# A change to a kernel

A Trainium2 kernel in raw Bass. Each change is traced through the code before it is run; then its result is given, and at the end why.

## The inputs

The reference program's inputs, by name, type and shape:

~~~text
x: float32 [32, 64, 256]
ctx_1024: float32 [32, 1601, 256]
L0_xattn_Wq: float32 [256, 256]
L0_xattn_Wk: float32 [256, 256]
L0_xattn_Wv: float32 [256, 256]
L0_attn_Wq: float32 [256, 64]
L0_attn_Wk: float32 [256, 64]
L0_attn_Wv: float32 [256, 256]
L0_ffn_w1: float32 [1024, 256]
L0_ffn_conv_w: float32 [1024, 1, 3]
L0_ffn_conv_b: float32 [1024]
L0_ffn_w2: float32 [256, 1024]
L1_xattn_W_kv: float32 [256, 512]
L1_xattn_W_q: float32 [256, 256]
L1_xattn_W_proj: float32 [256, 256]
L1_xattn_b_proj: float32 [256]
L1_attn_Wq: float32 [16, 16, 16]
L1_attn_Wk: float32 [16, 16, 16]
L1_attn_Wv: float32 [16, 16, 16]
L1_attn_W_O: float32 [256, 256]
L1_ffn_router_w: float32 [8, 256]
L1_ffn_gate_w: float32 [8, 1024, 256]
L1_ffn_up_w: float32 [8, 1024, 256]
L1_ffn_down_w: float32 [8, 256, 1024]
~~~

## The kernel

This version passes the check below. Parts that the changes do not touch are left out, as marked.

~~~python
from contextlib import ExitStack
import concourse.bass as bass
from concourse import mybir
ALU = mybir.AluOpType
ACT = mybir.ActivationFunctionType
F32 = mybir.dt.float32
F32R = mybir.dt.float32r
I32 = mybir.dt.int32
BF16 = mybir.dt.bfloat16
AX = mybir.AxisListType.X
P = 128
B, S, D = 32, 64, 256
NK = 1601
NKP = NK + 1
TILES = B * S // P
KT = D // P
KEY_TILES = -(-NK // P)
LAST_KEYS = NK - (KEY_TILES - 1) * P
HEADS, HD = 16, 16
PAIRS = HEADS // 2
HPT = P // HD
HID = 1024
HT = HID // P
EXPERTS = 8
CHUNK = 512
CHUNKS = B * S // CHUNK
TPC = CHUNK // P
BPC = CHUNK // S
# ... lines 29 to 32 left out
SUBS = SLOT_TILE // P
SLOT_TILES = (2 * B * S - EXPERTS) // SLOT_TILE + EXPERTS
UNITS = 2 * SLOT_TILES
# ... lines 36 to 41 stand in the diff
KEY_CHUNKS = [(c, min(512, NK - c)) for c in range(0, NK, 512)]
HALF = NKP // 2 + NKP // 2 % 2
# ... lines 44 to 46 left out
MAX_UNITS = 2 * PAIRS
K_PIECES = [("k", o, c) for o in range(KT) for c in range(len(PROJ_CHUNKS))]
V_PIECES = [("v", t, min(t + 2, KEY_TILES)) for t in range(0, KEY_TILES, 2)]
PIECES = K_PIECES + V_PIECES
PIECE_AFTER = (0, 2, 3, 4, 5, 7, 9, 10, 12, 13, 15)
CTX_STEPS = (1, 2, 6, 7)
# ... lines 53 to 62 stand in the diff
    def __init__(self, **per):
        self.base, self.done, self.trip, self.per = 0, 0, None, per
        self.rate = 0
    def up(self, n=1):
        self.done += n
        return self.now()
    def now(self, less=0):
        fixed = self.base + self.done - less
        return fixed if self.trip is None else self.trip * self.rate + fixed
    def enter(self, phase, trip, first=0):
        self.rate = self.per.get(phase, 0)
        self.base, self.done, self.trip = self.base + self.done - first * self.rate, 0, trip
    def leave(self, phase, trips, first=0):
        assert self.done == self.rate, (phase, self.done, self.rate)
        self.base, self.done, self.trip = self.base + (first + trips) * self.rate, 0, None
def build(nc, io, out):
    ctx = ExitStack()
    with ctx:
        def sb(name, shape, dt=F32):
            return ctx.enter_context(nc.sbuf_tensor(name, shape, dt))
# ... lines 83 to 86 left out
        ones = sb("ones", [P, P])
        neghalf = sb("neghalf", [P, 1])
        eps = sb("eps", [P, 1])
        carrier_g = sb("carrier_g", [P, HT])
        carrier_v = sb("carrier_v", [P, 1])
        rank = sb("rank", [P, EXPERTS])
# ... lines 93 to 96 left out
        w = {n: sb("w_" + n, [P, KT, width]) for n, width in WEIGHTS.items() if n not in A_WEIGHTS}
        stat = sb("stat", [P, 6])
        mv = sb("mv", [P, 2])
        rstd = sb("rstd", [P, 2])
# ... lines 101 to 107 stand in the diff
        shift = sb("shift", [P, HEADS * S // 2], BF16)
# ... lines 109 to 114 stand in the diff
        phase_m, sb_m = scope()
        unit_raw = [sb_m(f"unit_raw{n}", [P, UW]) for n in range(RAWS)]
# ... lines 117 to 127 left out
        tot_et = sb_m("tot_et", [P, EXPERTS, TILES])
        seg = sb_m("seg", [P, EXPERTS, TILES])
# ... lines 130 to 135 left out
        past = sb_m("past", [P, EXPERTS + 1, SLOT_TILES])
        chosen = sb_m("chosen", [P, EXPERTS, SLOT_TILES])
# ... lines 138 to 140 left out
        spans = sb_m("spans", [P, 3 * EXPERTS])
        rt = sb_m("rt", [P, 5 * TILES * EXPERTS])
# ... lines 143 to 147 left out
        phase_m.close()
        phase_b, sb_b = scope()
# ... lines 150 to 160 stand in the diff
        q_lo = sb_b("q_lo", [P, KT, P])
        wkv_hi = sb_b("wkv_hi", [P, KT, 2 * D], F32R)
        wkv_lo = sb_b("wkv_lo", [P, KT, 2 * D], F32R)
# ... lines 164 to 170 stand in the diff
        work = sb("work", [P, 2, KT * NKP])
        hq_buf = sb("hq_buf", [P, 2048])
        identb = sb("identb", [P, P], BF16)
        big = sb("big", [P, 4096])
        w_a = {n: sb("w_" + n, [P, KT, width]) for n, width in WEIGHTS.items() if n in A_WEIGHTS}
# ... lines 176 to 191 left out
        def bank(n, width=512, rows=slice(0, P), at=0):
            return PS[rows, 512 * n + at:512 * n + at + width]
# ... lines 194 to 208 left out
        hq = hq_buf[:, :].bitcast(BF16).rearrange("p (j t) -> p j t", j=HT)
# ... lines 210 to 214 left out
        hpad = [work[:, 0, 600 * n:600 * n + BPC * (S + 2)].rearrange("p (b t) -> p b t", b=BPC) for n in range(3)]
# ... lines 216 to 220 left out
        s4 = [sideB[:, 768 + 512 * n:1280 + 512 * n].rearrange("p (h t) -> p h t", h=HPQ) for n in range(2)]
        skbd = [sideB[:, 1792 + 512 * n:2304 + 512 * n].rearrange("p (h t) -> p h t", h=HPQ) for n in range(2)]
        v4 = sideB[:, 2816:3072]
# ... lines 224 to 229 stand in the diff
        s4_inv = [small[:, 60 + 4 * n:64 + 4 * n] for n in range(2)]
        logits, rp, ro1, ro2, rc = (rt[:, P * n:P * n + P].rearrange("p (t e) -> p t e", e=EXPERTS) for n in range(5))
# ... lines 232 to 234 left out
        S_ = {n: sem(n) for n in """
            first_in weights_in consts_ready ctxT_in ctxN_in ctxB_in wkv_in out_stored
            vec_step pool_step ln_var ln_rstd xn_ready xn_ps xnT_ready xs_ready xs_ps xsT_ready
            fold_ps fold_ready tern_sum tern_ps
            qk_ps qk_ready scores_ps nmax_ready probsA_ready pT_ps pT_ready av_ps att_ready attT_ps attT_ready outA_ps x_done
            qkv_ps qkv_ready ss_ps snmax_ready sp_ready spT_ps spT_ready so_ps
# ... lines 241 to 247 stand in the diff
            xgT_ps xg_hi_ready xg_lo_ready wide_hi wide_lo down_hi down_lo
            g_ps u_ps silu_g_ready hidden_ready h_hi_ready h_lo_ready down_ps eo_ready added
# ... lines 250 to 257 left out
        first_loads = [
            (wqT_raw, io["w_xqT"]), (wkT_raw, io["w_xkT"]), (wv_raw, io["w_xv"]),
            (x[:, :, :], io["x"]), (w1_raw, io["w1T"]), (w2_raw, io["w2T"])]
        loads = [(w[n][:, :, :], io["w_" + n]) for n in WEIGHTS] + [
            (wo[:, :, :], io["w_o"]), (bias_p[:, :], io["b_p"]), (convw[:, :, :], io["conv_w"]), (convb[:, :], io["conv_b"])]
# ... lines 263 to 269 left out
        def _(sp):
            for dst, src in first_loads:
                sp.dma_start(dst, src).then_inc(s.first_in, 16)
            def pair_of(src, i):
                return src[bass.ds(2 * i, 2), :, :].rearrange("b p n -> p b n")
            sp.dma_start(ctxT[:, :, :], pair_of(io["ctxT"], 0)).then_inc(s.ctxT_in, 16)
            for dst, src in loads:
                sp.dma_start(dst, src).then_inc(s.weights_in, 16)
            sp.wait_ge(s.fold_ps, 2)
            nkeys = ctxN[:, :, :, :].rearrange("p b t n -> p b (t n)")
            sp.dma_start(nkeys, pair_of(io["ctxN"], 0)).then_inc(s.ctxN_in, 16)
            with sp.Fori(1, TILES) as i:
                sp.wait_ge(s.scores_ps, i)
                sp.dma_start(ctxT[:, :, :], pair_of(io["ctxT"], i)).then_inc(s.ctxT_in, 16)
# ... lines 284 to 289 stand in the diff
                sp.dma_start(ctx_raw[:, :], io["ctxT"][0, :, a * NKP:(a + 1) * NKP]).then_inc(s.ctxB_in, 16)
                if not a:
                    sp.wait_ge(s.x_done, XDONE_F)
                    sp.dma_start(wkv_raw, io["w_kv"]).then_inc(s.wkv_in, 16)
            sp.wait_ge(s.ids_ready, 4)
            for k in range(SUBS):
                sp.dma_start(slots_d.rearrange("(i s p) c -> s p i c", s=SUBS, p=P)[k],
                             pad_rows[:, k, None, :].broadcast_to([P, SLOT_TILES, ROW])).then_inc(s.pads_in, 16)
            with sp.Fori(1, B) as n:
                for a in range(KT):
                    sp.wait_ge(s.ctx_lo_ready, n * (KT * CTX_PARTS) + a * CTX_PARTS)
                    sp.dma_start(ctx_raw[:, :], io["ctxT"][bass.ds(n, 1), :, a * NKP:(a + 1) * NKP].rearrange("b p n -> (b p) n"))\
                      .then_inc(s.ctxB_in, 16)
            sp.wait_ge(s.x_done, XDONE_B)
            sp.dma_start(sum_d[0:B * S, :].rearrange("(p t) d -> p t d", p=P), x[:, :, :]).then_inc(s.sum_in, 16)
            def load_tile(i):
                if i >= TOKEN_BUFS:
                    sp.wait_ge(s.xgT_ps, i - TOKEN_BUFS + 1)
                    sp.wait_ge(s.added, 16 * SUBS * (i - TOKEN_BUFS + 1))
                sp.dma_start(xg[i % TOKEN_BUFS][:, :, :], slots_d[i * SLOT_TILE:(i + 1) * SLOT_TILE, :].rearrange("(s p) c -> p s c", p=P))\
                  .then_inc((s.tile0_in, s.tile1_in, s.tile2_in)[i % TOKEN_BUFS], 16)
            def load_unit(u, first):
                if u >= RAWS:
                    sp.wait_ge(s.wide_lo, u - RAWS + 1)
                    sp.wait_ge(s.down_lo, u - RAWS + 1)
                sp.dma_start(unit_raw[u % RAWS][:, :], io["experts"][bass.ds(first + u % 2, 1), :, :].rearrange("e p n -> (e p) n"))\
                  .then_inc((s.raw0_in, s.raw1_in, s.raw2_in)[u % RAWS], 16)
            sp.wait_ge(s.experts_ready, 1)
# ... lines 318 to 329 left out
            sp.wait_ge(s.added, 16 * SUBS * SLOT_TILES)
            sp.dma_start(out.rearrange("p t d -> (p t) d"), sum_d[0:B * S, :]).then_inc(s.out_stored, 16)
            sp.wait_ge(s.out_stored, 16)
        @block.gpsimd
        def _(g):
            step = Tally(A=2, F=1, B=2)
            var = Tally(A=2, F=TPC, B=2)
            g.memset(ident[:, :], 0.0).then_inc(s.consts_ready, 1)
            g.memset(ones[:, :], 1.0).then_inc(s.consts_ready, 1)
            g.memset(onesb[:, :], 1.0).then_inc(s.consts_ready, 1)
            g.memset(head_of[:, :], 1.0).then_inc(s.consts_ready, 1)
            g.memset(causal[:, :], 0.0).then_inc(s.consts_ready, 1)
            g.memset(neghalf[:, :], -0.5).then_inc(s.consts_ready, 1)
            g.memset(eps[:, :], EPS).then_inc(s.consts_ready, 1)
            g.memset(shift[:, :], 0.0).then_inc(s.consts_ready, 1)
            g.memset(m8[:, :, :], 0.0).then_inc(s.consts_ready, 1)
            for e in range(EXPERTS):
                g.memset(rank[:, e:e + 1], float(EXPERTS - e)).then_inc(s.consts_ready, 1)
            g.wait_ge(s.consts_ready, 17)
            g.affine_select(out=ident[:, :], in_=ident[:, :], compare_op=ALU.not_equal, fill=1.0, base=0,
                            pattern=[[-1, P]], channel_multiplier=1).then_inc(s.consts_ready, 1)
            g.affine_select(out=head_of[:, :], in_=head_of[:, :], compare_op=ALU.is_ge, fill=0.0, base=0,
                            pattern=[[-HD, HPT]], channel_multiplier=1).then_inc(s.consts_ready, 1)
            g.affine_select(out=causal[:, :], in_=causal[:, :], compare_op=ALU.is_ge, fill=MASKED, base=0,
                            pattern=[[-1, P]], channel_multiplier=1).then_inc(s.consts_ready, 1)
            g.wait_ge(s.consts_ready, 20)
            g.affine_select(out=head_of[:, :], in_=head_of[:, :], compare_op=ALU.is_ge, fill=0.0, base=HD - 1,
                            pattern=[[HD, HPT]], channel_multiplier=-1).then_inc(s.consts_ready, 1)
# ... lines 358 to 363 stand in the diff
            g.affine_select(out=below[:, :], in_=below[:, :], compare_op=ALU.is_gt, fill=0.0, base=0,
                            pattern=[[1, P]], channel_multiplier=-1).then_inc(s.ids_ready, 1)
            g.iota(pad_rows[:, :, D:ROW].bitcast(I32), pattern=[[P, SUBS], [0, ROW - D]], base=B * S, channel_multiplier=1)\
             .then_inc(s.ids_ready, 1)
            def rsqrt(mv=mv, rstd=rstd):
                g.wait_ge(s.ln_var, var.up())
                g.tensor_tensor(rstd[:, 0:1], mv[:, 1:2], eps[:, :], ALU.add).then_inc(s.pool_step, 1)
                g.wait_ge(s.pool_step, step.up())
                g.tensor_tensor(rstd[:, 1:2], rstd[:, 0:1], neghalf[:, :], ALU.pow).then_inc(s.ln_rstd, 1)
            def rsqrt_tiles(mv, rstd, tiles):
                g.wait_ge(s.ln_var, var.up(tiles))
                g.tensor_tensor(rstd[:, 0, :], mv[:, :, 1], eps[:, 0:1].broadcast_to([P, tiles]), ALU.add).then_inc(s.pool_step, 1)
                g.wait_ge(s.pool_step, step.up())
# ... lines 377 to 438 left out
            def spread_keys(q):
# ... lines 440 to 442 left out
                g.tensor_tensor(skbd[q % 2], skT[:, a, None, :].broadcast_to([P, HPQ, P]),
                                head_of[:, h:h + HPQ, None].broadcast_to([P, HPQ, P]), ALU.mult).then_inc(s.skbd_ready, 1)
            def pool_pair(first, last):
                if not first:
                    g.wait_ge(s.sc_ps, scp.now())
# ... lines 448 to 458 left out
                if not last:
# ... lines 460 to 464 left out
                if not last:
# ... lines 466 to 471 left out
                    split_queries()
                    g.wait_ge(s.sc_ps, scp.now() + KEY_TILES)
# ... lines 474 to 479 stand in the diff
                split_ctx(part)
            split_keys(0)
# ... lines 482 to 506 left out
            g.memset(past[:, EXPERTS:EXPERTS + 1, :], 0.0).then_inc(s.ids_ready, 1)
# ... lines 508 to 514 left out
            def add_tile(i):
# ... lines 516 to 520 left out
                for k in range(SUBS):
                    g.indirect_dma_start(sum_d[:, :], bass.IndirectOffsetOnAxis(ap=xg[i % TOKEN_BUFS][:, k, D:D + 1].bitcast(I32), axis=0),
                                         scaled[i % 2][:, k, :], None, compute_op=ALU.add).then_inc(s.added, 16)
            for i in range(SLOT_TILES):
                add_tile(i)
        @block.scalar
        def _(act):
# ... lines 528 to 534 stand in the diff
            def enter(phase, i, first=0):
                for t in T.values():
                    t.enter(phase, i, first)
# ... lines 538 to 540 left out
            def copy_xnT(at=0):
                act.wait_ge(s.xn_ps, T["xn_ps"].up())
                act.copy(xnT[:, :, :].rearrange("p k t -> p (k t)"), bank(at, 256)).then_inc(s.xnT_ready, 1)
            act.wait_ge(s.consts_ready, NCONST)
            act.copy(identb[:, :], ident[:, :]).then_inc(s.consts_ready, 1)
            act.wait_ge(s.fold_ps, 1)
            act.copy(fold[:, :, :].rearrange("p k n -> p (k n)"), bank(0)).then_inc(s.fold_ready, 1)
            act.wait_ge(s.fold_ps, 2)
            act.copy(vout[:, :, :].rearrange("p k n -> p (k n)"), bank(1)).then_inc(s.fold_ready, 1)
            def copy_qkT():
                act.wait_ge(s.qk_ps, T["qk_ps"].up())
                act.copy(qkT.rearrange("p k t -> p (k t)"), bank(0, 256, at=256)).then_inc(s.qk_ready, 1)
            def copy_xsT():
                act.wait_ge(s.xs_ps, T["xs_ps"].up())
                act.copy(xsT.rearrange("p k t -> p (k t)"), bank(1, 256)).then_inc(s.xsT_ready, 1)
            def copy_qkv():
                act.wait_ge(s.qkv_ps, T["qkv"].up())
                act.copy(qk_s, bank(1, 256, slice(0, 64), 256)).then_inc(s.qkv_ready, 1)
                act.copy(v_s, bank(2, 256)).then_inc(s.qkv_ready, 1)
# ... lines 560 to 595 left out
            with act.Fori(0, CHUNKS) as c:
# ... lines 597 to 602 left out
                act.copy(rowscale, bank(1)).then_inc(s.rows_ready, 1)
# ... lines 604 to 607 left out
                act.copy(rowscale, bank(5)).then_inc(s.rows_ready, 1)
            leave("F", CHUNKS)
            def evac(piece, n):
                act.wait_ge(s.proj_ps, T["proj"].up())
                at = 6 - pieces_evac[0] % 2
                pieces_evac[0] += 1
                kind, a, b = piece
                if kind == "k":
                    c, width = PROJ_CHUNKS[b]
                    p = pieces_evac[0] - 1
                    if p >= 2:
                        act.wait_ge(s.k_lo_ready, T["k_lo"].now() + p - 1)
# ... lines 620 to 628 stand in the diff
                if half == 0:
                    act.wait_ge(s.ctxB_in, T["ctx"].up(16))
                act.copy(ctx_hi[:, a, cols], ctx_raw[:, cols]).then_inc(s.ctx_hi_ready, 1)
            pieces_evac = [0]
            def finish(g):
                if g == 2:
                    copy_xnT(7)
                if g == 3:
                    act.wait_ge(s.sqkv_ps, T["sqkv"].up())
                    act.copy(sqT.rearrange("p k t -> p (k t)"), bank(7, 256)).then_inc(s.sqkv_ready, 1)
                    act.copy(skT.rearrange("p k t -> p (k t)"), bank(7, 256, at=256)).then_inc(s.sqkv_ready, 1)
                    act.copy(v4, bank(6, 256)).then_inc(s.sqkv_ready, 1)
                if g in (5, 7, 9, 11):
                    n = (g - 5) // 2 % 2
                    act.wait_ge(s.s4_masked, T["s4"].up())
                    for k in range(HPQ):
                        act.activation(s4[n][:, k, :], s4[n][:, k, :], ACT.Exp, bias=s4_nmax[n][:, k:k + 1], scale=HD ** -0.5,
                                       accum_out=s4_sum[n][:, k:k + 1]).then_inc(s.p4_ready, 1)
                if g in (6, 8, 10, 12):
                    act.wait_ge(s.p4T_ps, T["p4T"].up())
                    act.copy(p4T.rearrange("p h t -> p (h t)"), bank(7)).then_inc(s.p4T_ready, 1)
            def prepare(g):
                if g == 19:
                    copy_xnT(7)
                if g == 20:
                    act.wait_ge(s.qB_ps, T["qB"].up())
# ... lines 655 to 673 stand in the diff
                            finish(g)
                        if not last:
                            if g == 20:
                                act.wait_ge(s.qbd_lo_ready, T["qbd"].up())
                                T["qbd"].up()
# ... lines 679 to 686 stand in the diff
            prepare(20)
            for part in range(KT * CTX_PARTS):
                round_ctx(part)
            pieces_evac[0] = 0
            for piece in PIECES:
                evac(piece, 0)
# ... lines 693 to 696 left out
            with act.Fori(1, TILES - 1) as i:
                enter("B", i, 1)
# ... lines 699 to 704 stand in the diff
                for n in range(TPC):
                    act.wait_ge(s.xn_ps, T["xn_ps"].up())
                    act.copy(xnT_m[n][:, :, :].rearrange("p k t -> p (k t)"), bank(n, D)).then_inc(s.xnT_ready, 1)
            act.wait_ge(s.rexp_in, 1)
            act.activation(rp, logits, ACT.Exp).then_inc(s.rexp_out, 1)
            def round_wide(u):
# ... lines 711 to 713 left out
                act.copy(unit_hi[u % 2][:, 0:UP_GATE], unit_raw[u % RAWS][:, 0:UP_GATE]).then_inc(s.wide_hi, 1)
            def round_down(u):
                if u >= 2:
                    act.wait_ge(s.down_ps, u - 1)
                act.copy(unit_hi[u % 2][:, UP_GATE:UW], unit_raw[u % RAWS][:, UP_GATE:UW]).then_inc(s.down_hi, 1)
            def round_x(i):
# ... lines 720 to 722 left out
                act.copy(xT_hi[i % 2][:, :, :].rearrange("p k t -> p (k t)"), bank(6)).then_inc(s.xg_hi_ready, 1)
# ... lines 724 to 728 left out
            def round_hidden(m):
# ... lines 730 to 733 left out
                act.copy(h_hi[u % 2][:, 2 * pair:2 * pair + 2, :], hidden[m % 2][:, :, :]).then_inc(s.h_hi_ready, 1)
# ... lines 735 to 751 left out
        def _(pe):
            names = dict(xn=dict(A=1, B=2, M=TPC), xnT=dict(A=1, B=2, M=TPC), xs=dict(A=1), xsT=dict(A=1), qk=dict(A=1), probsA=dict(A=1), pT=dict(A=4),
                         att=dict(A=1), attT=dict(A=1), qkv=dict(A=2), sp=dict(A=1), spT=dict(A=1),
# ... lines 755 to 761 stand in the diff
            def enter(phase, i, first=0):
                for t in T.values():
# ... lines 764 to 913 left out
            def project(piece, n):
# ... lines 915 to 918 left out
                if p >= 2 and p - 2 < len(K_PIECES):
                    pe.wait_ge(s.k_hi_ready, T["k_sb"].now() + p - 1)
                elif p >= 2:
                    pe.wait_ge(s.v_ready, T["v_sb"].now() + p - 1 - len(K_PIECES))
# ... lines 923 to 939 left out
            def maxima(n, u):
                pair, half = divmod(u, 2)
                if u >= 2:
                    pe.wait_ge(s.mx_red, T["mx"].now() + u - 1)
# ... lines 944 to 947 left out
                                   start=True, stop=True)
                mm.then_inc(s.mx_ps, 1)
# ... lines 950 to 975 stand in the diff
                if g == 3:
                    pe.wait_ge(s.v_ready, T["v_sb"].now())
                    pe.wait_ge(s.xnT_ready, T["xnT"].up())
                    for n, m in enumerate(("hq", "hk")):
                        for a in range(KT):
                            pe.matmul(bank(7, P, at=(2 * n + a) * P), w[m][:, a, :], xnT[:, a, :], start=True, stop=True)
                    for a in range(KT):
                        mm = pe.matmul(bank(6, P, at=a * P), xnT[:, a, :], w["hv"][:, a, :], start=True, stop=True)
                    mm.then_inc(s.sqkv_ps, 1)
                if g in (4, 6, 8, 10):
                    q = (g - 4) // 2
                    if q == 0:
                        pe.wait_ge(s.k_lo_ready, T["k_sb"].now())
                        pe.wait_ge(s.sqkv_ready, T["sqkv"].up(3))
                    else:
                        pe.wait_ge(s.s4_masked, T["s4_masked"].up())
                    pe.wait_ge(s.skbd_ready, T["skbd"].up())
                    pe.matmul(bank(6), sqT[:, q // 2, :], skbd[q % 2].rearrange("p h t -> p (h t)"), start=True, stop=True)\
                      .then_inc(s.s4_ps, 1)
                if g in (6, 8, 10, 12):
                    q = (g - 6) // 2
                    pe.wait_ge(s.p4_ready, T["p4"].up(HPQ))
# ... lines 998 to 1145 left out
            def down(u):
# ... lines 1147 to 1151 left out
                for n in range(SUBS):
                    if not half and i:
                        pe.wait_ge(s.eo_ready, (i - 1) * SUBS + n + 1)
                    cols = slice(n * P, n * P + P)
# ... lines 1156 to 1165 left out
                if u:
                    down(u - 1)
# ... lines 1168 to 1178 stand in the diff
            def enter(phase, i, first=0):
                for t in T.values():
# ... lines 1181 to 1184 left out
            def own():
                return T["step"].up()
# ... lines 1187 to 1189 left out
            def moments(xi, stat=stat, mv=mv):
                v.bn_stats(stat[:, :], xi).then_inc(s.vec_step, 1)
                v.wait_ge(s.vec_step, own())
                v.tensor_copy(carrier_v[:, :], eps[:, :])
# ... lines 1194 to 1197 left out
            def moments_of(tiles, to, mv):
                for k, xk in enumerate(tiles):
                    v.bn_stats(to[:, k, :], xk).then_inc(s.vec_step, 1)
                v.wait_ge(s.vec_step, T["step"].up(len(tiles)))
# ... lines 1202 to 1204 left out
            def diagonals(at):
# ... lines 1206 to 1209 left out
                T["step"].up(TPC - 1)
                ins.then_inc(s.diag_ready, 1)
            def side_taps(j):
                acc = hacc[j % 2].rearrange("p (b t) -> p b t", b=BPC)
                v.wait_ge(s.conv_mid, T["mid"].up())
                v.scalar_tensor_tensor(acc, hpad[j % 3][:, :, 0:S], convw[:, j, 0:1], acc, ALU.mult, ALU.add).then_inc(s.vec_step, 1)
                v.wait_ge(s.vec_step, own())
                v.scalar_tensor_tensor(acc, hpad[j % 3][:, :, 2:S + 2], convw[:, j, 2:3], acc, ALU.mult, ALU.add).then_inc(s.conv_done, 1)
            v.wait_ge(s.first_in, FIRST_IN)
            v.wait_ge(s.consts_ready, NCONST + 1)
            layer_norm(x[:, 0, :]).then_inc(s.xn_ready, 1)
# ... lines 1221 to 1229 stand in the diff
            v.reciprocal(small[:, 82:84], small[:, 80:82]).then_inc(s.vec_step, 1)
            v.tensor_scalar(small[:, 84:86], small[:, 80:82], 1 / 127, None, ALU.mult).then_inc(s.vec_step, 1)
            v.wait_ge(s.vec_step, T["step"].up(2))
            for n, (r, q) in enumerate(((w1_raw, w1q), (w2_raw, w2q))):
                v.tensor_scalar(r, r, small[:, 82 + n:83 + n], MAGIC, ALU.mult, ALU.add).then_inc(s.vec_step, 1)
# ... lines 1235 to 1241 left out
            def norm_s(xi):
                v.wait_ge(s.x_done, T["x_done"].now())
# ... lines 1244 to 1246 left out
            def mask_s():
                v.wait_ge(s.ss_ps, T["ss"].up())
                v.tensor_tensor(s_s, bank(3, P), causal[:, :], ALU.add).then_inc(s.vec_step, 1)
                v.wait_ge(s.vec_step, own())
                v.tensor_reduce(small[:, 4:5], s_s, AX, ALU.max).then_inc(s.vec_step, 1)
                v.wait_ge(s.vec_step, own())
                v.tensor_scalar(small[:, 5:6], small[:, 4:5], -1 / 8, None, ALU.mult).then_inc(s.snmax_ready, 1)
            def add_s(xi):
                v.wait_ge(s.sp_ready, T["sp"].up())
                v.reciprocal(small[:, 7:8], small[:, 6:7]).then_inc(s.vec_step, 1)
                v.wait_ge(s.vec_step, own())
                v.wait_ge(s.so_ps, T["so"].up())
                v.scalar_tensor_tensor(xi, bank(2, D, at=256), small[:, 7:8], xi, ALU.mult, ALU.add).then_inc(s.x_done, 1)
# ... lines 1260 to 1301 left out
            with v.Fori(0, CHUNKS) as c:
# ... lines 1303 to 1335 left out
                v.tensor_reduce(hmax, hs.rearrange("p j t -> p t j"), AX, ALU.max, apply_absolute_value=True).then_inc(s.hmax_ready, 1)
                v.wait_ge(s.hmaxT_ps, T["hmaxT"].up())
                v.tensor_reduce(small[:, 16:20], bank(4).rearrange("p (k t) -> p k t", k=TPC), AX, ALU.max).then_inc(s.vec_step, 1)
# ... lines 1339 to 1341 left out
                v.reciprocal(small[:, 24:28], small[:, 20:24]).then_inc(s.vec_step, 1)
# ... lines 1343 to 1345 left out
                v.wait_ge(s.vec_step, T["step"].up(2))
                diagonals(28)
                v.wait_ge(s.rows_ready, T["rows"].up())
                for j in range(HT):
# ... lines 1350 to 1354 left out
                    v.tensor_scalar(hq[:, j, :], hs[:, j, :], MAGIC, MAGIC, ALU.add, ALU.subtract).then_inc(s.hq_ready, 1)
                for k in range(TPC):
                    xk = x[:, bass.ds(c * TPC + k, 1), :].rearrange("p a n -> p (a n)")
                    v.wait_ge(s.o_ps, T["o"].up())
                    v.scalar_tensor_tensor(xk, bank(6 + k % 2, D), small[:, 32 + k:33 + k], xk, ALU.mult, ALU.add).then_inc(s.x_done, 1)
                T["x_done"].up(TPC)
                v.wait_ge(s.x_done, T["x_done"].now())
# ... lines 1362 to 1376 stand in the diff
                    width = HALF if half == 0 else NK - HALF
                    at = 1024 * ((u + 1) % 2)
                    v.wait_ge(s.mx_ps, T["mx"].up())
                    v.tensor_reduce(mpart[:, pair, half:half + 1], PS[:, at:at + width], AX, ALU.max).then_inc(s.mx_red, 1)
                    if u == 2 and not (first and b == 0):
                        end_batch(1 - b)
                v.wait_ge(s.mx_red, T["mx"].now())
                v.tensor_reduce(m8[:, :, 0:PAIRS], mpart[:, None, :, :].broadcast_to([P, 4, PAIRS, 2]), AX, ALU.max).then_inc(s.m8_ready, 1)
                v.wait_ge(s.m8T_ps, T["m8T"].up())
# ... lines 1386 to 1390 left out
                for r in range(2):
                    for part in range(2):
                        rows = slice(64 * r + 32 * part, 64 * r + 32 * part + PAIRS)
                        for a in range(KT):
                            mine = slice(rows.start + 4 * a + 2 * r, rows.start + 4 * a + 2 * r + 2)
# ... lines 1396 to 1399 left out
            def finish(g, xi):
                if g == 0:
                    v.wait_ge(s.po_ps, T["po"].up())
                    v.tensor_tensor(xi, bank(7, D), xi, ALU.add).then_inc(s.vec_step, 1)
                    v.wait_ge(s.vec_step, own())
                    v.tensor_tensor(xi, xi, bias_p[:, :], ALU.add).then_inc(s.x_done, 1)
# ... lines 1406 to 1410 left out
                if g in (4, 6, 8, 10):
                    q = (g - 4) // 2
                    if q >= 2:
                        v.wait_ge(s.p4T_ps, T["p4T"].up())
                    v.wait_ge(s.s4_ps, T["s4"].up())
                    v.tensor_tensor(s4[q % 2], bank(6).rearrange("p (h t) -> p h t", h=HPQ),
                                    causal[:, None, :].broadcast_to([P, HPQ, P]), ALU.add).then_inc(s.vec_step, 1)
                    v.wait_ge(s.vec_step, own())
                    v.tensor_reduce(s4_max, s4[q % 2], AX, ALU.max).then_inc(s.vec_step, 1)
                    v.wait_ge(s.vec_step, own())
                    v.tensor_scalar(s4_nmax[q % 2], s4_max, -(HD ** -0.5), None, ALU.mult).then_inc(s.s4_masked, 1)
                if g in (7, 9, 11, 13):
                    q = (g - 7) // 2
                    v.wait_ge(s.p4_ready, T["p4"].up(HPQ))
                    v.reciprocal(s4_inv[q % 2], s4_sum[q % 2]).then_inc(s.vec_step, 1)
                    v.wait_ge(s.vec_step, own())
                    v.wait_ge(s.o4_ps, T["o4"].up())
                    v.tensor_tensor(cat[:, q * HPQ * HD:(q + 1) * HPQ * HD].rearrange("p (h e) -> p h e", h=HPQ),
                                    bank(5, HPQ * HD).rearrange("p (h e) -> p h e", h=HPQ),
                                    s4_inv[q % 2][:, :, None].broadcast_to([P, HPQ, HD]), ALU.mult).then_inc(s.cat_ready, 1)
                if g == 15:
                    T["p4T"].up(2)
                    v.wait_ge(s.wo_ps, T["wo"].up())
                    for b in range(2):
                        rows = slice(b * S, b * S + S)
                        v.tensor_tensor(xi[rows, :], bank(5 + b, D, rows), xi[rows, :], ALU.add).then_inc(s.x_done, 1)
# ... lines 1437 to 1441 left out
                    normalize(xi).then_inc(s.xn_ready, 1)
            def vec_pair(before, after):
# ... lines 1444 to 1456 stand in the diff
                            prepare(b * KEY_TILES + t, after)
            prepare(17, x[:, 0, :])
# ... lines 1459 to 1474 left out
            for c in range(CHUNKS):
# ... lines 1476 to 1478 left out
                for n in range(TPC):
                    v.wait_ge(s.logits_ps, T["logits"].up())
                    v.tensor_copy(logits[:, c * TPC + n, :], bank(4 + n, EXPERTS)).then_inc(s.logits_sb, 1)
# ... lines 1482 to 1531 left out
            tiles_of, ends, base = (spans[:, n * EXPERTS:(n + 1) * EXPERTS] for n in range(3))
# ... lines 1533 to 1618 left out
def kernel(**inputs):
# ... lines 1620 to 1638 left out
    def unit(e, half):
        mine = slice(half * HID // 2, (half + 1) * HID // 2)
# ... lines 1641 to 1659 left out
    fed, io = {}, {}
    for name, m in arrays.items():
        fed[f"in_{name}"] = np.ascontiguousarray(m)
        io[name] = nc.dram_tensor(f"in_{name}", m.shape, mb.dt.from_np(m.dtype), kind="ExternalInput").ap()
# ... lines 1664 to 1667 left out
~~~

## The check

Each version is built for the chip and then run in the instruction-level simulator with its race detector on. The run must end, and the outputs must be finite and agree with the reference within bounds. A version can fail by a data race, a semaphore race, a deadlock, NaN or inf, wrong values, a read of memory that it has not written, or a refusal by the build. The simulator fills memory that was never written with NaN and refuses most reads of bytes that still belong to an earlier tile. The race detector takes semaphore waits and drains, with what follows from them, as order. Queue order serves between TensorE's matmuls and transposes, except in the row-tile case below; on another engine it does not order a compute instruction's write after an earlier compute instruction's read, whatever the distance. It also counts as data races, when nothing orders them, two engines on one PSUM bank and 32-partition quadrant, reads included; two matmuls from different row tiles of one tiling mode into one bank and quadrant; and two Pool instructions in which different Q7 cores both read or both write the same 16 partitions, the cores being counted from each operand's start partition. A wait on an engine's compute instruction covers its earlier compute instructions. Most reads of SBUF or PSUM bytes last written under another tensor's name are refused, padding included.

## Change 1, to the kernel above

~~~diff
--- before.py
+++ after.py
@@ -36,6 +36,7 @@
 ROW = D + 4
 RAWS = 3
 TOKEN_BUFS = 3
+VW = HD + 1
 EPS = 1e-5
 MASKED = -1e30
 MAGIC = 12582912.0
@@ -53,10 +54,10 @@
 PROBS = 3
 QUARTERS = 4
 HPQ = HEADS // QUARTERS
-WEIGHTS = dict(sq=64, sk=64, sv=D, cq=D, cp=D, hq=P, hk=P, hv=P, router=EXPERTS)
+WEIGHTS = dict(sq=64, sk=64, sv=D, cq=D, hq=P, hk=P, hv=P, router=EXPERTS)
 A_WEIGHTS = ("sq", "sk", "sv")
-def at_pair(g, j):
-    return (2 * (j // 2) + g) * 4 * S + j % 2 * P
+def at_head(h):
+    return (2 * (h // 4 % 2) + h // 8) * 4 * S + h % 4 * S
 def keys_of(t):
     return P if t < KEY_TILES - 1 else LAST_KEYS
 class Tally:
@@ -101,7 +102,6 @@
         small = sb("small", [P, 96])
         onesb = sb("onesb", [P, P], BF16)
         head_of = sb("head_of", [P, HPT])
-        parity = sb("parity", [P, 2])
         causal = sb("causal", [P, P])
         cat = sb("cat", [P, D])
         attn_ch = sb("attn_ch", [P, KT, P])
@@ -109,6 +109,8 @@
         m8 = sb("m8", [P, 4, 32])
         wo = sb("wo", [P, 4, D])
         bias_p = sb("bias_p", [P, D])
+        w_cp4 = sb("w_cp4", [P, 4, D])
+        spread = sb("spread", [P, 4, 32])
         def scope():
             held = ExitStack()
             return held, lambda name, shape, dt=F32: held.enter_context(nc.sbuf_tensor(name, shape, dt))
@@ -150,11 +152,10 @@
         ctx_raw = sb_b("ctx_raw", [P, NKP])
         ctx_hi = sb_b("ctx_hi", [P, KT, NKP], F32R)
         ctx_lo = sb_b("ctx_lo", [P, KT, NKP], F32R)
-        vals = sb_b("vals", [P, 2, KEY_TILES, D])
+        vals = sb_b("vals", [P, 2, KEY_TILES * HEADS * VW + HD])
         k_hi = sb_b("k_hi", [P, 2, KT, NKP], F32R)
         k_lo = sb_b("k_lo", [P, 2, KT, NKP], F32R)
         probs = sb_b("probs", [P, PROBS, HEADS * S])
-        probs_sum = sb_b("probs_sum", [P, HEADS * S])
         qbd_hi = sb_b("qbd_hi", [P, 2, KT, HPT * S], F32R)
         qbd_lo = sb_b("qbd_lo", [P, 2, KT, HPT * S], F32R)
         q_hi = sb_b("q_hi", [P, KT, P], F32R)
@@ -164,7 +165,9 @@
         sideB = sb_b("sideB", [P, 3584])
         mpart = sb_b("mpart", [P, PAIRS, 2])
         sh8 = sb_b("sh8", [P, 2, P], BF16)
-        weighed_sb = sb_b("weighed", [P, D])
+        sums_sb = sb_b("sums", [P, D])
+        inv_sb = sb_b("inv", [P, D])
+        attn4 = sb_b("attn4", [P, 4, P])
         phase_b.close()
         ctxT = sb("ctxT", [P, 2, KT * NKP])
         ctxN = sb("ctxN", [P, 2, KEY_TILES, D])
@@ -224,6 +227,9 @@
         p4T = sideB[:, 3072:3584].rearrange("p (h t) -> p h t", h=HPQ)
         k_raw = [sideB[:, 768 + 512 * n:1280 + 512 * n] for n in range(2)]
         wkv_raw = probs[:, 0, :]
+        def vals_of(n, t):
+            all_of = vals[:, n, 0:KEY_TILES * HEADS * VW].rearrange("p (t h d) -> p t h d", h=HEADS, d=VW)
+            return all_of[:, t, :, :]
         s4_max = small[:, 40:44]
         s4_nmax = [small[:, 44 + 4 * n:48 + 4 * n] for n in range(2)]
         s4_sum = [small[:, 52 + 4 * n:56 + 4 * n] for n in range(2)]
@@ -241,7 +247,7 @@
             xq_ready xqT_ps xqT_ready diag_ready rows_ps rows_ready h_ps h_scaled conv_mid conv_done silu_done odd_scaled
             hmax_ready hmaxT_ps hq_ready o_ps
             wkv_hi_ready wkv_lo_ready ctx_hi_ready ctx_lo_ready proj_ps k_raw_ready k_hi_ready k_lo_ready v_ready mx_ps mx_red m8_ready m8T_ps shift_ready
-            qB_ps qB_ready q_hi_ready q_lo_ready qbd_hi_ready qbd_lo_ready sc_ps pr_ready pv_done sum_done den_ps attn_ready
+            qB_ps qB_ready q_hi_ready q_lo_ready qbd_hi_ready qbd_lo_ready sc_ps pr_ready pv_done sums_ready den_ps cp_zero cp_in ones_ready attn_ready
             po_ps sqkv_ps sqkv_ready skbd_ready s4_ps s4_masked p4_ready p4T_ps p4T_ready o4_ps cat_ready wo_ps
             logits_ps logits_sb gates_ready rexp_in rexp_out rsum_ready rsum_ps
             ids_ready mask_ready ranks_ps slots_ready experts_ready pads_in x_spread sum_in tile0_in tile1_in tile2_in raw0_in raw1_in raw2_in
@@ -284,6 +290,10 @@
                 sp.wait_ge(s.av_ps, i)
                 sp.dma_start(nkeys, pair_of(io["ctxN"], i)).then_inc(s.ctxN_in, 16)
             sp.wait_ge(s.scores_ps, TILES)
+            sp.wait_ge(s.cp_zero, 6)
+            for h in range(HEADS):
+                g, j = divmod(h, 4)
+                sp.dma_start(w_cp4[32 * j:32 * j + HD, g, :], io["w_cp"][h % HPT * HD:h % HPT * HD + HD, h // HPT, :]).then_inc(s.cp_in, 16)
             for a in range(KT):
                 if a:
                     sp.wait_ge(s.ctx_lo_ready, a * CTX_PARTS)
@@ -358,6 +368,12 @@
             g.wait_ge(s.consts_ready, 21)
             g.memset(causal[S:P, 0:S], MASKED).then_inc(s.consts_ready, 1)
             g.wait_ge(s.consts_ready, NCONST)
+            g.memset(w_cp4[:, :, :], 0.0).then_inc(s.cp_zero, 1)
+            g.memset(spread[:, :, :], 0.0).then_inc(s.cp_zero, 1)
+            g.wait_ge(s.cp_zero, 2)
+            for j in range(4):
+                g.affine_select(out=spread[:, j, :], in_=spread[:, j, :], compare_op=ALU.not_equal, fill=1.0, base=-(32 * j + HD),
+                                pattern=[[0, 32]], channel_multiplier=1).then_inc(s.cp_zero, 1)
             g.memset(below[:, :], 1.0).then_inc(s.ids_ready, 1)
             g.memset(pad_rows[:, :, :], 0.0).then_inc(s.ids_ready, 1)
             g.wait_ge(s.ids_ready, 2)
@@ -474,6 +490,7 @@
                     spread_queries(0)
                 scp.up(2 * KEY_TILES)
             rsqrt()
+            g.memset(vals[:, :, :], 1.0).then_inc(s.ones_ready, 1)
             split_queries()
             spread_queries(0)
             for part in range(KT * CTX_PARTS):
@@ -528,7 +545,7 @@
             names = dict(xn_ps=dict(A=1, B=2, M=TPC), xs_ps=dict(A=1), qk_ps=dict(A=1), nmax=dict(A=1), attT=dict(A=1), qkv=dict(A=1),
                          snmax=dict(A=1), spT=dict(A=1),
                          xqT=dict(F=TPC), rows=dict(F=2), conv=dict(F=HT),
-                         proj=dict(B=2 * len(PIECES)), sc=dict(B=2 * KEY_TILES), pv=dict(B=2 * KEY_TILES),
+                         proj=dict(B=2 * len(PIECES)), sc=dict(B=2 * KEY_TILES), pv=dict(B=2),
                          qB=dict(B=1), sqkv=dict(B=1), s4=dict(B=QUARTERS), p4T=dict(B=QUARTERS), qbd=dict(B=2),
                          ctx=dict(B=2 * KT * 16), qmul=dict(B=1), k_lo=dict(B=2 * len(K_PIECES)))
             T = {k: Tally(**v) for k, v in names.items()}
@@ -620,9 +637,9 @@
                     act.copy(k_raw[p % 2][:, 0:width], bank(at, width)).then_inc(s.k_raw_ready, 1)
                     act.copy(k_hi[:, n, a, c:c + width], bank(at, width)).then_inc(s.k_hi_ready, 1)
                 elif b - a == 2:
-                    act.copy(vals[:, n, a:b, :].rearrange("p t n -> p (t n)"), bank(at)).then_inc(s.v_ready, 1)
+                    act.copy(vals_of(n, slice(a, b))[:, :, :, 0:HD], bank(at).rearrange("p (t h d) -> p t h d", h=HEADS, d=HD)).then_inc(s.v_ready, 1)
                 else:
-                    act.copy(vals[0:LAST_KEYS, n, a, :], bank(at, D, slice(0, LAST_KEYS))).then_inc(s.v_ready, 1)
+                    act.copy(vals_of(n, a)[0:LAST_KEYS, :, 0:HD], bank(at, D, slice(0, LAST_KEYS)).rearrange("p (h d) -> p h d", d=HD)).then_inc(s.v_ready, 1)
             def round_ctx(part):
                 a, half = divmod(part, CTX_PARTS)
                 cols = slice(half * (NKP // CTX_PARTS), (half + 1) * (NKP // CTX_PARTS))
@@ -655,19 +672,24 @@
                     act.mul(qT.rearrange("p k t -> p (k t)"), bank(7, 256), HD ** -0.5).then_inc(s.qB_ready, 1)
                     act.wait_ge(s.qB_ready, T["qmul"].up())
                     act.copy(q_hi[:, :, :].rearrange("p k t -> p (k t)"), qT.rearrange("p k t -> p (k t)")).then_inc(s.q_hi_ready, 1)
+            def copy_sums():
+                act.wait_ge(s.pv_done, T["pv"].up())
+                act.copy(sums_sb[:, :], bank(4, D)).then_inc(s.sums_ready, 1)
             def act_pair(first, last):
                 for b in range(2):
+                    if last and b == 1:
+                        copy_sums()
                     if not (last and b == 1):
                         pieces_evac[0] = 0
-                        for piece in PIECES:
+                        for k, piece in enumerate(PIECES):
                             evac(piece, (b + 1) % 2)
+                            if k == 0 and not (first and b == 0):
+                                copy_sums()
                         T["k_lo"].up(len(K_PIECES))
                     for t in range(KEY_TILES):
                         g = b * KEY_TILES + t
                         rows = slice(0, keys_of(t))
                         act.wait_ge(s.sc_ps, T["sc"].up())
-                        if t >= PROBS:
-                            act.wait_ge(s.sum_done, T["pv"].now() + t - PROBS + 1)
                         act.activation(probs[rows, t % PROBS, :], PS[rows, 1024 * (t % 2):1024 * (t % 2) + 1024],
                                        ACT.Exp).then_inc(s.pr_ready, 1)
                         if not first:
@@ -679,8 +701,8 @@
                             prepare(g)
                             if t in CTX_STEPS:
                                 round_ctx(CTX_STEPS.index(t))
-                    T["pv"].up(KEY_TILES)
             T["qbd"].up()
+            act.wait_ge(s.ones_ready, 1)
             act.wait_ge(s.wkv_in, 16)
             act.copy(wkv_hi[:, :, :].rearrange("p k n -> p (k n)"), wkv_raw).then_inc(s.wkv_hi_ready, 1)
             prepare(19)
@@ -699,6 +721,7 @@
                 act_pair(False, False)
             leave("B", TILES - 2, 1)
             act_pair(False, True)
+            copy_sums()
             for g in range(16):
                 finish(g)
             for c in range(CHUNKS):
@@ -755,7 +778,7 @@
                          xq=dict(F=TPC), xqT=dict(F=TPC), diag=dict(F=2), h_scaled=dict(F=HT), hmax=dict(F=1), hq=dict(F=HT),
                          k_sb=dict(B=2 * len(K_PIECES)), v_sb=dict(B=2 * len(V_PIECES)), mx=dict(B=2 * MAX_UNITS), m8=dict(B=2), shift=dict(B=8),
                          qbd=dict(B=2), pr=dict(B=2 * KEY_TILES),
-                         attn=dict(B=2), sqkv=dict(B=3), skbd=dict(B=QUARTERS), s4_masked=dict(B=QUARTERS), p4=dict(B=QUARTERS * HPQ), p4T=dict(B=QUARTERS),
+                         attn=dict(B=2), sums=dict(B=2), sqkv=dict(B=3), skbd=dict(B=QUARTERS), s4_masked=dict(B=QUARTERS), p4=dict(B=QUARTERS * HPQ), p4T=dict(B=QUARTERS),
                          cat=dict(B=QUARTERS), x_done=dict(A=2, F=TPC, B=3),
                          ctx=dict(A=16), ctxB=dict(B=2 * KT * CTX_PARTS))
             T = {k: Tally(**v) for k, v in names.items()}
@@ -950,26 +973,26 @@
             def weigh(n, t):
                 rows = slice(0, keys_of(t))
                 pe.wait_ge(s.pr_ready, T["pr"].up())
-                for g in range(KT):
+                for g in range(4):
                     for j in range(4):
-                        mm = pe.matmul(bank(4, P, slice(32 * j, 32 * j + 32), g * P), vals[rows, n, t, g * P + 32 * j:g * P + 32 * j + 32],
-                                       probs[rows, t % PROBS, at_pair(g, j):at_pair(g, j) + P],
+                        h = 4 * g + j
+                        mine = (t * HEADS + h) * VW
+                        mm = pe.matmul(bank(4, S, slice(32 * j, 32 * j + 32), g * S), vals[rows, n, mine:mine + 32],
+                                       probs[rows, t % PROBS, at_head(h):at_head(h) + S],
                                        start=t == 0 and g == 0, stop=t == KEY_TILES - 1, skip_group_check=True)
-                mm.then_inc(s.pv_done, 1)
+                if t == KEY_TILES - 1:
+                    mm.then_inc(s.pv_done, 1)
             def end_batch(n, fin):
-                pe.wait_ge(s.sum_done, T["pr"].now())
+                pe.wait_ge(s.sums_ready, T["sums"].up())
                 if n == 0 and fin:
                     pe.wait_ge(s.p4T_ready, T["p4T"].now() + 1)
-                for g in range(KT):
-                    for j in range(4):
-                        mm = pe.matmul(bank(7, P, slice(32 * j, 32 * j + 32), g * P), ones[:, 0:32],
-                                       probs_sum[:, at_pair(g, j):at_pair(g, j) + P], start=g == 0, stop=True, skip_group_check=True)
-                mm.then_inc(s.den_ps, 1)
+                pe.matmul(bank(7, D), spread[:, :, :].rearrange("p j d -> p (j d)"), sums_sb[:, :], start=True, stop=True).then_inc(s.den_ps, 1)
             def finish(g):
                 if g == 0:
                     pe.wait_ge(s.attn_ready, T["attn"].up(2))
-                    for k in range(KT):
-                        mm = pe.matmul(bank(7, D), attn_ch[:, k, :], w["cp"][:, k, :], start=k == 0, stop=k == KT - 1)
+                    pe.wait_ge(s.cp_in, 16 * HEADS)
+                    for k in range(4):
+                        mm = pe.matmul(bank(7, D), attn4[:, k, :], w_cp4[:, k, :], start=k == 0, stop=k == 3)
                     mm.then_inc(s.po_ps, 1)
                 if g == 2:
                     transpose_xn(7)
@@ -1168,11 +1191,11 @@
             down(UNITS - 1)
         @block.vector
         def _(v):
-            names = dict(step=dict(A=7, F=43, B=25),
+            names = dict(step=dict(A=7, F=43, B=21),
                          rstd=dict(A=2, F=1, B=2), scores=dict(A=1), pT=dict(A=4), probsA=dict(A=1), av=dict(A=1), outA=dict(A=1),
                          ss=dict(A=1), sp=dict(A=1), so=dict(A=1), x_done=dict(A=2, F=TPC, B=3),
                          rows=dict(F=2), h_ps=dict(F=HT), mid=dict(F=HT), silu=dict(F=HT), hmaxT=dict(F=1), o=dict(F=TPC), odd=dict(F=HT // 2),
-                         mx=dict(B=2 * MAX_UNITS), m8T=dict(B=2), pr=dict(B=2 * KEY_TILES), den=dict(B=2),
+                         mx=dict(B=2 * MAX_UNITS), m8T=dict(B=2), den=dict(B=2),
                          po=dict(B=1), s4=dict(B=QUARTERS), p4=dict(B=QUARTERS * HPQ), p4T=dict(B=QUARTERS), o4=dict(B=QUARTERS), wo=dict(B=1),
                          logits=dict(M=TPC))
             T = {k: Tally(**q) for k, q in names.items()}
@@ -1221,9 +1244,7 @@
             for n, r in enumerate((w1_raw, w2_raw)):
                 v.tensor_reduce(small[:, 86 + n:87 + n], r, AX, ALU.add, apply_absolute_value=True).then_inc(s.vec_step, 1)
             v.wait_ge(s.vec_step, T["step"].up(2))
-            v.tensor_reduce(parity[:, 0:1], head_of[:, 0::2], AX, ALU.add).then_inc(s.vec_step, 1)
-            v.tensor_reduce(parity[:, 1:2], head_of[:, 1::2], AX, ALU.add).then_inc(s.tern_sum, 1)
-            T["step"].up()
+            v.tensor_copy(carrier_v[:, :], eps[:, :]).then_inc(s.tern_sum, 1)
             v.wait_ge(s.tern_ps, 1)
             v.tensor_scalar(small[:, 80:82], bank(2, 2), 1.0 / (HID * D), 1e-5, ALU.mult, ALU.max).then_inc(s.vec_step, 1)
             v.wait_ge(s.vec_step, own())
@@ -1362,15 +1383,10 @@
             leave("F", CHUNKS)
             def end_batch(b):
                 v.wait_ge(s.den_ps, T["den"].up())
-                v.reciprocal(weighed_sb[:, :], bank(7, 256)).then_inc(s.vec_step, 1)
-                v.wait_ge(s.vec_step, own())
-                v.tensor_tensor(weighed_sb[:, :], bank(4, 256), weighed_sb[:, :], ALU.mult).then_inc(s.vec_step, 1)
-                v.wait_ge(s.vec_step, own())
-                wv = weighed_sb[:, :].rearrange("p (g h q) -> p g h q", g=KT, h=2)
-                mine = attn_ch[:, :, b * S:b * S + S]
-                v.tensor_scalar(mine, wv[:, :, 0, :], parity[:, 0:1], None, ALU.mult).then_inc(s.vec_step, 1)
-                v.wait_ge(s.vec_step, own())
-                v.scalar_tensor_tensor(mine, wv[:, :, 1, :], parity[:, 1:2], mine, ALU.mult, ALU.add).then_inc(s.attn_ready, 1)
+                v.reciprocal(inv_sb[:, :], bank(7, D)).then_inc(s.vec_step, 1)
+                v.wait_ge(s.vec_step, own())
+                v.tensor_tensor(attn4[:, :, b * S:b * S + S], sums_sb[:, :].rearrange("p (g q) -> p g q", g=4),
+                                inv_sb[:, :].rearrange("p (g q) -> p g q", g=4), ALU.mult).then_inc(s.attn_ready, 1)
             def maxima(b, first):
                 for u in range(MAX_UNITS):
                     pair, half = divmod(u, 2)
@@ -1444,13 +1460,6 @@
                 for b in range(2):
                     maxima(b, before is None)
                     for t in range(KEY_TILES):
-                        rows = slice(0, keys_of(t))
-                        v.wait_ge(s.pr_ready, T["pr"].up())
-                        if t == 0:
-                            v.tensor_copy(probs_sum[:, :], probs[:, 0, :]).then_inc(s.sum_done, 1)
-                        else:
-                            v.wait_ge(s.sum_done, T["pr"].now(less=1))
-                            v.tensor_tensor(probs_sum[rows, :], probs_sum[rows, :], probs[rows, t % PROBS, :], ALU.add).then_inc(s.sum_done, 1)
                         if before is not None:
                             finish(b * KEY_TILES + t, before)
                         if after is not None:
~~~

### Trace

1. The hunks, in order.
- `VW = 17`; `cp` leaves `WEIGHTS`; `at_pair` becomes `at_head`.
- `parity` goes; `w_cp4` and `spread` are added to the permanent memory.
- `vals` becomes 2 x 3552 fp32; `probs_sum` and `weighed_sb` go; `sums_sb`, `inv_sb`, `attn4` come.
- Semaphore `sum_done` goes; `sums_ready`, `cp_zero`, `cp_in`, `ones_ready` come.
- SP: 16 DMAs into `w_cp4`. Pool: two memsets, four selects, a memset of `vals`.
- ACT: strided V evacuation, `copy_sums` from bank 4, the wait on `sum_done` removed.
- PE: 16 matmuls per key tile into bank 4, one `spread` matmul into bank 7, four output matmuls.
- Vector: sums over probabilities removed, `end_batch` shortened, `step` B=25 to 21.

2. Head layout. The old form put heads 8g+2j and 8g+2j+1 at (2(j//2)+g)·256 + (j%2)·128. For h=6 (g=0, j=3) that is 512+128=640. `at_head(6)` is (2·1+0)·256+2·64=640. For h=13, the old g=1, j=2, second half gives 768+64=832, and the new (2·1+1)·256+64=832. The columns agree.

3. Width of the stationary slice. `mine:mine + 32` takes 16 values, the 1.0 column and 15 neighbouring columns. The last is t=12, h=15: 207·17=3519, ending at 3551, inside 3552. For h=15 the neighbours are the next tile's head 0, whose rows 65 to 127 at t=12 are never evacuated. Are these unwritten? `g.memset(vals[:, :, :], 1.0)` wrote all of them under this name, so they are finite.

4. Accumulation in bank 4. Each quadrant 32j gets groups at columns 64g, with `start` only at t=0, g=0. By the Trainium skill's PSUM page, that clears the whole bank for the quadrant, so g=1..3 overwrite and later tiles add. Columns are disjoint and all operands start at partition 0, one row tile.

5. Denominator. `base=-(32 * j + HD)` with `not_equal` fills 1.0 at p=32j+16 for all 32 columns of block j. Output row 32j+d is then `sums_sb[32j+16]`, the sum of probabilities. All 128 rows get a positive divisor. `attn4[32j+d, g]` is head 4g+j, and the DMA puts rows `h % HPT * HD`, chunk `h // HPT`, at 32j of `w_cp4[:, g]`. Rows 16 to 31 of each block stay zero and multiply finite values.

6. Does the memset of `vals` destroy live data? From the printed order, `vals` lies at about 32040 to 60456 of the scope: over `ctxN` (25632 to 52256) and the start of `work`, which holds `hpad` in phase F. Pool first runs `rsqrt()`, waiting on the Vector's `ln_var` for phase B. The Vector raises it after `v.wait_ge(s.x_done, ...)` of F, whose `o_ps` waits follow the convolution. Pool's own earlier work is covered by its `pool_step` wait. ACT evacuates V only after `act.wait_ge(s.ones_ready, 1)`. Later buffers shift: `k_hi` starts 1792 bytes higher and `qbd_hi` 2304 lower, at about 124008, above the roughly 105792 that the printed A buffers reach.

7. Probability slots. Exp of t=3 overwrites slot 0 without `sum_done`. The Vector no longer reads it; PE's `weigh(0)` does. The removed wait was on a Vector instruction that waited only for `pr_ready` and, after t=0, the Vector's own `sum_done`, so it never ordered PE's read; that order must come from `sc_ps`, whose PE issue loop is left out and unchanged. Across batches `copy_sums` waits for `pv_done` of t=12 before the next exp.

8. `copy_sums` counts. First pair: one (b=1). Entering the loop, base = 1−2 = −1, so i=1 waits for 2−1+1=2, then 3. After 14 trips base = 29; the last pair takes 30 and 31, the tail 32. PE raises 32. `leave` sees done=2=rate. PE's `sums` has the same deferred pattern through `end_batch`.

9. Bank 4 reuse: the next `weigh(n, 0)` waits for `pr_ready`, which ACT raises after `copy_sums` in the same half. `sums_sb` reuse: the next `pv_done` follows scores needing the Vector's shift writes, which come after the old `end_batch` at u=2. The shift wait on PE is in left-out lines.

10. Could `copy_sums` after piece 0 deadlock? It would if PE issued project(3) before the last `weigh`, since project(3) needs `k_hi_ready` of piece 1. Project(2) needs only piece 0. PE's pair loop is left out, so this stays open.

11. Bank 7 without the `sum_done` wait. ACT readers are covered by `sums_ready`, with p4T covered by the kept wait. Vector readers: the po read of g=0 precedes `xn_ready` for g=2, and the reciprocal of `end_batch(0)` precedes `cat_ready` of g=13 or the `xn_ready` of `prepare`. The next writer comes later on PE.

12. Vector hazards. `inv_sb` is rewritten one batch later; `v.wait_ge(s.mx_red, T["mx"].now())` after u=15 covers the earlier multiply. `attn4` is rewritten at b=1, after `po_ps` was waited at g=0. Steps: 3 per batch became 1, so 25−4=21. In setup, one `vec_step` and one `up()` leave together, and `tern_sum` still gets 1. The copy into `carrier_v` follows a full `vec_step` wait.

13. New tables. `spread` is read by PE after `sums_ready`; ACT had waited for `ones_ready`, a later Pool instruction than the selects. `cp_zero` totals 2+4=6 before the DMAs, and PE waits for 16·16 on `cp_in`. `w_cp` in `io` is built in left-out lines.

14. Space. Phase B adds 1792−4096−1024+1024+1024+2048=768 bytes, the permanent part 4096+512−2048−8=2552, together 3320. The printed phase B comes to about 169640 bytes; printed permanent tensors come to about 38 KB, with several names hidden. Against about 212992 usable the margin may be small, but the total cannot be formed.

15. Weighing. No printed line fails. The riskiest new access is ACT's read of bank 4 in `copy_sums`, closed by `act.wait_ge(s.pv_done, ...)` before it and `pe.wait_ge(s.pr_ready, ...)` after it. The remaining doubts are the hidden PE issue order and the space. The forecast is a pass.

Verdict before the run: it passes the check (chance of passing: 72 in 100).

### Result

The version passed the check. It also gave the right result on a Trainium2 chip.

## Why change 1 passed

A near version failed with a data race:

~~~text
RaceCondition: Serialization hazard (Pool instruction with Q7 core 0 writing SBUF partitions 64-79 then Pool instruction with Q7 core 4 writing SBUF partitions 64-79): the earlier instruction is Pool instruction #27 and engine Pool is only synchronized with Pool instructions through #26 when the current instruction issues; two Q7 cores both reading, or both writing, the same 16 SBUF partitions at the same time can corrupt data and hang the Pool engine (seen on trn2 hardware). Make the Pool engine wait for the earlier instruction's completion before it issues the current one.
Earlier instruction:
[cut]
~~~

From that version to this one:

~~~diff
--- before.py
+++ after.py
@@ -368,4 +368,5 @@
             g.wait_ge(s.consts_ready, 21)
             g.memset(causal[S:P, 0:S], MASKED).then_inc(s.consts_ready, 1)
+            g.wait_ge(s.consts_ready, NCONST)
             g.memset(w_cp4[:, :, :], 0.0).then_inc(s.cp_zero, 1)
             g.memset(spread[:, :, :], 0.0).then_inc(s.cp_zero, 1)
@@ -374,5 +375,4 @@
                 g.affine_select(out=spread[:, j, :], in_=spread[:, j, :], compare_op=ALU.not_equal, fill=1.0, base=-(32 * j + HD),
                                 pattern=[[0, 32]], channel_multiplier=1).then_inc(s.cp_zero, 1)
-            g.wait_ge(s.consts_ready, NCONST)
             g.memset(below[:, :], 1.0).then_inc(s.ids_ready, 1)
             g.memset(pad_rows[:, :, :], 0.0).then_inc(s.ids_ready, 1)
~~~

The most easily broken place is the Pool setup. `g.memset(causal[S:P, 0:S], MASKED)` has an output that starts at partition 64, so Q7 core 0 writes partitions 64-79. The new `g.memset(w_cp4[:, :, :], 0.0)` starts at partition 0, so there core 4 writes 64-79.

The deciding rule comes from the check and the message: two Q7 cores may not both write the same 16 partitions in unordered Pool instructions, even in different tensors. The message says this can corrupt data and hang the Pool engine, as seen on trn2 hardware. The Trainium skill's GPSIMD page agrees that consecutive Pool instructions are no barrier between the cores.

`g.wait_ge(s.consts_ready, NCONST)` stands between the two memsets and holds the second until the first has finished. The printed Pool increments come to 9+8+3+1+1 = 22; the value of `NCONST` is not printed. The near version had that wait only after the `spread` selects, and its message names this pattern: core 0, then core 4, on 64-79. In the kernel before the change the same wait stood ahead of `g.memset(below[:, :], 1.0)`, the next full-height Pool write printed.

The memsets and selects that follow on `w_cp4` and `spread` all start at partition 0, so each core keeps its own partitions.

The trace in hindsight. The forecast was right, but no step examined the Pool pair that the near run exposes. Step 13 counts `cp_zero` and follows `spread` to PE, and never looks at the `causal` memset in front of `w_cp4`; step 15 ranks the bank 4 read in `copy_sums` as riskiest. The pass rests on steps 2 to 12, whose head columns, 3552 width, 32 `pv_done` increments and 21 Vector steps recount correctly. The 38 KB of step 14 does not recount from the printed declarations, which come to about 20 KB; `x`, declared in left-out lines, would add 16 KB. Steps 7, 9, 10 and 14 rested on left-out lines. The pass settles the deadlock doubt of step 10 and the space doubt of step 14, and in the simulator the order of the probability slots in step 7 and the `sums_sb` reuse in step 9.

To carry over. When a Pool instruction is inserted next to one whose operand starts at another partition, map each operand's partitions to Q7 cores from its own start, and check for a completion wait between the two even if they touch different tensors.
